# Language-model tower: embedding, attention, bidirectional Mamba and a feed-forward block

A Trainium2 kernel in raw Bass, and a series of changes to it. Each change is traced through the code, then its result is given.

The kernel runs in phases, each a block in which the five engines have their own instruction streams and meet only through semaphores, most of which start at `ONE`. The attention phase handles G = 8 groups of HG = 4 heads in NC = 4 chunks of CH = 512 queries. PE computes scores and value products, ACT takes exponentials into `probs`, DVE finds the row maxima, and the negated maxima are transposed, copied to `neg_rows` and stored into `q_st` by the sync queue, so that the score matmul subtracts them. `attention_out` loads the row sums, inverts them, stores them to `inv_scr`, and reads them back broadcast to scale the attention output before projection and normalization. `mamba` loads its weights, projects, convolves and scans along the sequence, and `mamba_out_and_ffn` adds the two directions and the feed-forward part.

## The inputs

The reference program's inputs, by name, type and shape:

~~~text
x: int32 [2, 2048]
L0_tok_emb: float32 [8000, 256]
L0_tok_wq: float32 [256, 256]
L0_tok_bq: float32 [256]
L0_tok_wk: float32 [256, 256]
L0_tok_bk: float32 [256]
L0_tok_wv: float32 [256, 256]
L0_tok_bv: float32 [256]
L0_tok_wo: float32 [256, 256]
L0_tok_bo: float32 [256]
L0_attn_f_in_w: float32 [1024, 256]
L0_attn_f_conv_w: float32 [512, 4]
L0_attn_f_conv_b: float32 [512]
L0_attn_f_xproj_w: float32 [48, 512]
L0_attn_f_dt_w: float32 [512, 16]
L0_attn_f_dt_b: float32 [512]
L0_attn_f_A_log: float32 [512, 16]
L0_attn_f_D: float32 [512]
L0_attn_f_out_w: float32 [256, 512]
L0_attn_b_in_w: float32 [1024, 256]
L0_attn_b_conv_w: float32 [512, 4]
L0_attn_b_conv_b: float32 [512]
L0_attn_b_xproj_w: float32 [48, 512]
L0_attn_b_dt_w: float32 [512, 16]
L0_attn_b_dt_b: float32 [512]
L0_attn_b_A_log: float32 [512, 16]
L0_attn_b_D: float32 [512]
L0_attn_b_out_w: float32 [256, 512]
L0_ffn_U1: float32 [256, 64]
L0_ffn_V1: float32 [64, 1024]
L0_ffn_b1: float32 [1024]
L0_ffn_U2: float32 [1024, 64]
L0_ffn_V2: float32 [64, 256]
L0_ffn_b2: float32 [256]
~~~

## The kernel

This version passes the check below. Parts that the changes do not touch are left out, as marked.

~~~python
import concourse.bass as bass
from concourse import mybir
from contextlib import ExitStack, contextmanager
import numpy as np
FP32 = mybir.dt.float32
BF16 = mybir.dt.bfloat16
I32 = mybir.dt.int32
U32 = mybir.dt.uint32
ALU = mybir.AluOpType
ACT = mybir.ActivationFunctionType
AX = mybir.AxisListType
P = 128
B, S, D = 2, 2048, 256
T = B * S
VOCAB = 8000
H, DK = 16, 16
HG = 4
G = B * H // HG
PARTS = 3
Q_PART = [0, 0, 1, 1, 0, 2, 1]
K_PART = [0, 1, 0, 1, 2, 0, 2]
KQ = DK * len(Q_PART)
KQM = KQ + PARTS
CH = 512
NC = S // CH
NT = S // P
KD = D // P
VW = 32
LN_EPS = 1e-5
DI, DS, DC, R = 512, 16, 4, 16
ND = DI // P
TC = 1024
X_B, X_C, X_DT = 0, 32, 64
X_BC = (X_B, X_C)
XPW = X_DT + R
FF, RK = 1024, 64
TWO_BF16_ONES = float(np.array([0x3F803F80], np.uint32).view(np.float32)[0])
ONE = 1
@contextmanager
def semaphores(nc):
    taken = []
    def sem(name, start=ONE):
        taken.append(nc.alloc_semaphore(name=name))
# ... lines 44 to 54 left out
def embed_and_project(nc, sem, x, emb, weights, biases, q_scr, k_scr, v_all):
    with ExitStack() as ctx:
        def sb(name, shape, dt):
            return ctx.enter_context(nc.sbuf_tensor(name, shape, dt))
        def pb(name, shape, dt):
            return ctx.enter_context(nc.psum_tensor(name, shape, dt))
# ... lines 61 to 64 left out
        NI = T // P
# ... lines 66 to 90 left out
        stored = [[sem(f"{n}_stored{p}") for p in range(2)] for n in "qk"]
        def chunks(eng):
            with eng.Fori(0, B) as b:
                with eng.Fori(0, NC // 2) as j:
                    for buf in range(2):
                        yield b, j * 2 + buf, b * NC + j * 2 + buf, buf
        with nc.Block() as block:
            @block.sync
            def _(sp):
                sp.dma_start(ids_i[:, :], x.rearrange("b (n p) -> (b n) p", p=P)).then_inc(ids_in, 16)
                for w, src in zip(w_sb, weights):
                    sp.dma_start(w[:, :, :], src.rearrange("(k p) n -> p k n", p=P)).then_inc(w_in, 16)
                for bc, src in zip(b_col, biases):
                    sp.dma_start(bc[:, :], src.rearrange("(k p) -> p k", p=P),
                                 allow_slow_non_contiguous=True).then_inc(w_in, 16)
                sp.dma_start(bv_row[:, :], biases[2].partition_broadcast(P)).then_inc(w_in, 16)
                for b, c, n, buf in chunks(sp):
                    for a, scr in enumerate((q_scr, k_scr)):
                        sp.wait_ge(parts_ok[a], ONE + n + 1)
                        for i in range(PARTS):
                            dst = scr[i, bass.ds(b, 1), :, bass.ds(c * CH, CH)].rearrange("b (k p) s -> p (b k) s", p=P)
                            sp.dma_start(dst, parts[a][:, buf, i]).then_inc(stored[a][buf], 16)
                for a in range(2):
                    for buf in range(2):
                        sp.wait_ge(stored[a][buf], ONE + 16 * PARTS * B * NC // 2)
            @block.gpsimd
            def _(pool):
                identity(nc.gpsimd, ident[:, :], cleared, ident_ok)
                for b, c, n, buf in chunks(pool):
                    pool.wait_ge(rows_free, ONE + n + 1)
                    pool.wait_ge(ids_ok, ONE + 1)
                    nc.gpsimd.tensor_copy(ids_c[:, buf], ids_t[:, bass.ds(n * 4, 4)]).then_inc(ids_copied, 1)
                    pool.wait_ge(ids_copied, ONE + n + 1)
                    pool.nop(nofuse=True)
                    for t in range(4):
                        nc.gpsimd.indirect_dma_start(
                            rows[:, buf, t], None, emb,
                            bass.IndirectOffsetOnAxis(ids_c[:, buf, t:t + 1], 0)).then_inc(rows_in[buf], 16)
            @block.tensor
            def _(pe):
# ... lines 131 to 162 left out
            def _(act):
                act.wait_ge(w_in, ONE + 96)
                for b, c, n, buf in chunks(act):
                    act.wait_ge(ht_ps, ONE + n + 1)
                    nc.scalar.activation(hT[:, buf], ps_t[:, :, :], ACT.Copy).then_inc(ht_ok, 1)
                    for a in range(2):
                        act.wait_ge(mm_done[a], ONE + n + 1)
                        act.wait_ge(parts_ok[a], ONE + n)
                        for m in range(KD):
                            nc.scalar.activation(full[a][:, m], ps_qk[a][:, m], ACT.Identity,
                                                 bias=b_col[a][:, m:m + 1]).then_inc(full_ok[a], 1)
            @block.vector
            def _(dve):
# ... lines 176 to 186 left out
                for b, c, n, buf in chunks(dve):
# ... lines 188 to 207 left out
                    last.then_inc(v_ok, 1)
def weight_transposes(nc, sem, sb, ident, banks, dirs, win_scr, xp_scr, dtw_scr, ow_scr):
    win = sb("w_in", [P, 2, 2 * DI // P, D], FP32)
    xp = sb("w_xp", [R + 2 * DS, 2, DI], FP32)
# ... lines 212 to 220 left out
    for z in range(2):
# ... lines 222 to 225 left out
        for k in range(ND):
# ... lines 227 to 231 left out
            for m in range(KD):
                blocks.append((ow[:, z, m, cols], P, P, [(ow_t[:, z, k, m * P:(m + 1) * P], 0, P)]))
    def load(eng):
        for z, w in enumerate(dirs):
            eng.dma_start(win[:, z], w["in_w"].rearrange("(m p) k -> p m k", p=P)).then_inc(loaded, 16)
            eng.dma_start(xp[:, z], w["xproj_w"]).then_inc(loaded, 16)
            eng.dma_start(dtw[:, z], w["dt_w"].rearrange("(k p) r -> p k r", p=P)).then_inc(loaded, 16)
            eng.dma_start(ow[:, z], w["out_w"].rearrange("(m p) k -> p m k", p=P)).then_inc(loaded, 16)
    def clear():
        nc.gpsimd.memset(xp_t[:, :, :, :], 0.0).then_inc(pads_ok, 1)
    def transpose(pe, i):
# ... lines 243 to 245 left out
        if i >= len(banks):
            pe.wait_ge(copied, ONE + i - len(banks) + 1)
        nc.tensor.transpose(banks[i % len(banks)][0:cols, 0:rows], src, ident[0:rows, 0:rows]).then_inc(transposed, 1)
    def copy(act, i):
        _, rows, cols, dsts = blocks[i]
# ... lines 251 to 255 left out
        last.then_inc(copied, 1)
    def store(eng):
        eng.wait_ge(copied, ONE + len(blocks))
        for z in range(2):
            eng.dma_start(win_scr[z].rearrange("(k p) m -> p k m", p=P), win_t[:, z]).then_inc(stored, 16)
            eng.dma_start(xp_scr[z], xp_t[:, z]).then_inc(stored, 16)
            eng.dma_start(dtw_scr[z], dtw_t[:, z]).then_inc(stored, 16)
            eng.dma_start(ow_scr[z], ow_t[:, z]).then_inc(stored, 16)
    return load, clear, transpose, copy, store, len(blocks), copied, stored
def attention(nc, sem, q_scr, k_scr, v_all, o_scr, weights):
    with ExitStack() as ctx:
        def sb(name, shape, dt):
            return ctx.enter_context(nc.sbuf_tensor(name, shape, dt))
        def pb(name, shape, dt):
            return ctx.enter_context(nc.psum_tensor(name, shape, dt))
        k_st = sb("a_k", [P, 2, HG, S], BF16)
        q_st = sb("a_q", [P, 2, NC, HG, CH], BF16)
        v_st = sb("a_v", [P, 2, NT, HG, VW], FP32)
        probs = sb("a_probs", [P, 2, HG, CH], FP32)
        o_sb = sb("a_o", [P, 2, CH], FP32)
        ident = sb("a_ident", [P, P], BF16)
        NM = HG * NC
        mx = sb("a_mx", [P, NM, NC], FP32)
        neg = sb("a_neg", [P, NM], FP32)
        neg_rest = sb("a_neg_rest", [P, NM], FP32)
        neg_parts = sb("a_neg_parts", [P, PARTS, NM], BF16)
# ... lines 282 to 304 left out
        BLK = NM * NC
        AHEAD = 2
        NEG = 15
        ITEMS = BLK + 1
# ... lines 309 to 312 left out
        ps_n = ps_m[0:PARTS * NM, NEG % 3].bitcast(BF16)[:, 0:P]
        def groups(eng, body):
            with eng.Fori(0, (G - 2) // 2) as i:
                for buf in range(2):
                    body(i * 2 + buf, buf, False)
            body(G - 2, 0, False)
            body(G - 1, 1, True)
        with nc.Block() as block:
            @block.sync
            def _(sp):
                def load(g, buf, heads=range(HG), parts=range(len(Q_PART))):
                    for h in heads:
                        for stack, scr, part in ((k_st, k_scr, K_PART), (q_st, q_scr, Q_PART)):
                            src = scr.rearrange("a b (g h d) s -> a (b g) h d s", h=HG, d=DK)
                            for i in parts:
                                a = part[i]
                                rows = src[a, bass.ds(g, 1), h].rearrange("g d s -> (g d) s")
                                dst = stack[i * DK:(i + 1) * DK, buf]
                                if stack is k_st:
                                    sp.dma_start(dst[:, h], rows).then_inc(loaded[buf][h], 16)
                                else:
                                    sp.dma_start(dst[:, :, h], rows.rearrange("d (c s) -> d c s", s=CH)
                                                 ).then_inc(loaded[buf][h], 16)
                def store_neg(m, buf, c):
                    sp.wait_ge(neg_t, ONE + m + 1)
                    for i in range(PARTS):
                        dst = q_st[KQ + i:KQ + i + 1, buf, bass.ds(c, 1)].rearrange("a c h (s n) -> a (c h s) n", n=P)
                        sp.dma_start(dst, neg_rows[i * NM:(i + 1) * NM, :]).then_inc(neg_in, 16)
                    sp.wait_ge(neg_in, ONE + 16 * PARTS * (m + 1))
                    sp.nop(nofuse=True)
                first_parts, last_part = range(len(Q_PART) - 1), [len(Q_PART) - 1]
                load(0, 0, [0], first_parts)
                sp.wait_ge(ones_ok, ONE + 1)
                load(0, 0, [0], last_part)
                load(0, 0, range(1, HG))
                store_neg(0, 0, 0)
                sp.wait_ge(ones_ok, ONE + 2)
                load(1, 1)
                def body(g, buf, last):
                    with sp.Fori(1, NC) as c:
                        store_neg(g * NC + c, buf, c)
                    if not last:
                        store_neg(g * NC + NC, 1 - buf, 0)
                        if not (isinstance(g, int) and g == G - 2):
                            sp.wait_ge(scored, ONE + (g + 1) * NC * NT * 2)
                            load(g + 2, buf)
                groups(sp, body)
            @block.gpsimd
            def _(pool):
                nc.gpsimd.memset(v_st[:, :, :, :, :], 0.0).then_inc(consts, 1)
                pool.wait_ge(consts, ONE + 1)
                nc.gpsimd.memset(v_st[:, :, :, :, DK:DK + 1], 1.0).then_inc(consts, 1)
                pool.wait_ge(consts, ONE + 2)
                identity(nc.gpsimd, ident[:, :], a_cleared, a_ident_ok)
# ... lines 367 to 391 left out
                def body(g, buf, last):
                    if not last:
                        pool.wait_ge(pv_done, ONE + g * NC * NT)
                        pool.nop(nofuse=True)
                        stage_v(g + 1, 1 - buf)
                    with pool.Fori(AHEAD, NC if last else NC + AHEAD) as c:
                        split(g * NC + c)
                groups(pool, body)
            @block.tensor
            def _(pe):
                def max_blocks(m, buf, c, first, end, loads=None):
                    for i in range(first, end):
                        h, st, tc = i // 16, i // 4 % 4, i % 4
# ... lines 405 to 418 left out
                def transpose_neg(m, read):
                    pe.wait_ge(neg_split, ONE + m + 1)
                    pe.wait_ge(m_maxed, ONE + read)
                    pe.nop(nofuse=True)
                    nc.tensor.transpose(ps_n, neg_parts[:, :, :].rearrange("p a m -> p (a m)"),
                                        ident[:, :]).then_inc(neg_ps, 1)
                def values(buf, t):
                    for h in range(HG):
                        last = nc.tensor.matmul(ps_o[h * VW:(h + 1) * VW, :], v_st[:, buf, t, h],
                                                probs[:, t % 2, h], start=t == 0, stop=t == NT - 1)
                    last.then_inc(pv_done, 1)
                def chunk(g, buf, c, first, m_buf, m_c, with_neg):
                    e = g * NC + c
                    pe.wait_ge(neg_in, ONE + 16 * PARTS * (e + 1))
                    taken = 0
                    def maximum():
                        nonlocal taken
                        if m_buf is not None:
# ... lines 437 to 439 left out
                    for t in range(NT):
                        maximum()
                        for half in range(2):
                            pe.wait_ge(exped, ONE + e * NT * 2 + t * 2 + half + 1)
                            for i in range(2):
                                last = nc.tensor.matmul(ps_s[half][:, i], k_st[0:KQM, buf, 2 * half + i, t * P:(t + 1) * P],
# ... lines 446 to 451 left out
                        if with_neg and t == 3:
                            if m_buf is None:
                                transpose_neg(e + 1, G * NC * BLK + 2)
                            else:
                                transpose_neg(e + 1, (e + AHEAD) * BLK + NEG)
                        maximum()
                        if t > 0 or not first:
                            pe.wait_ge(exped, ONE + e * NT * 2 + t * 2 + 2)
                            if t == 1:
                                pe.wait_ge(o_copied, ONE + e)
                            values(buf, (t - 1) % NT)
                pe.wait_ge(a_ident_ok, ONE + 1)
                pe.wait_ge(consts, ONE + 2)
                PER_BLOCK = 2
                W_BLOCKS = w_count // PER_BLOCK
                max_blocks(0, 0, 0, 0, BLK - W_BLOCKS, 16 * 2 * len(Q_PART))
                pe.wait_ge(ident32_ok, ONE + 1)
                for i in range(W_BLOCKS):
                    for j in range(PER_BLOCK):
                        w_transpose(pe, PER_BLOCK * i + j)
                    max_blocks(0, 0, 0, BLK - W_BLOCKS + i, BLK - W_BLOCKS + i + 1, 16 * 2 * len(Q_PART))
                max_blocks(1, 0, 1, 0, NEG)
                transpose_neg(0, BLK + NEG)
                max_blocks(1, 0, 1, NEG, BLK)
                pe.wait_ge(w_copied, ONE + w_count)
                def body(g, buf, last):
                    pe.wait_ge(v_staged, ONE + g + 1)
                    pe.nop(nofuse=True)
                    chunk(g, buf, 0, True, buf, AHEAD, True)
                    with pe.Fori(1, NC - AHEAD) as c:
                        chunk(g, buf, c, False, buf, c + AHEAD, True)
                    if last:
                        with pe.Fori(NC - AHEAD, NC - 1) as c:
                            chunk(g, buf, c, False, None, None, True)
                        chunk(g, buf, NC - 1, False, None, None, False)
                    else:
                        with pe.Fori(NC - AHEAD, NC) as c:
                            chunk(g, buf, c, False, 1 - buf, c - (NC - AHEAD), True)
                    pe.wait_ge(exped, ONE + (g * NC + NC) * NT * 2 + 2)
                    values(buf, NT - 1)
                groups(pe, body)
            @block.scalar
            def _(act):
                def copy_neg(m):
                    act.wait_ge(neg_ps, ONE + m + 1)
                    act.wait_ge(neg_in, ONE + 16 * PARTS * m)
                    nc.scalar.activation(neg_rows[:, :], ps_n, ACT.Copy).then_inc(neg_t, 1)
                def copy_out(g, c, e):
                    act.wait_ge(pv_done, ONE + NT * e)
                    act.wait_ge(o_stored, ONE + 16 * HG * (e - 1))
                    nc.scalar.activation(o_sb[:, 0], ps_o[:, :], ACT.Copy).then_inc(o_copied, 1)
                    act.wait_ge(o_copied, ONE + e)
                    for h in range(HG):
                        act.dma_start(o_scr[bass.ds(g, 1), h, :, bass.ds(c * CH, CH)].rearrange("g r s -> (g r) s"),
                                      o_sb[h * VW:h * VW + DK + 1, 0]).then_inc(o_stored, 16)
                def chunk(g, c, first, with_neg):
                    e = g * NC + c
                    for t in range(NT):
                        if with_neg and t == 4:
                            copy_neg(e + 1)
                        if t >= 1 or not first:
                            act.wait_ge(pv_done, ONE + e * NT + t - 1)
                        for half in range(2):
                            act.wait_ge(scored, ONE + e * NT * 2 + t * 2 + half + 1)
                            nc.scalar.activation(probs[:, t % 2, 2 * half:2 * half + 2], ps_s[half][:, :, :], ACT.Exp,
                                                 scale=float(DK) ** -0.5).then_inc(exped, 1)
                        if t == 0 and not first:
                            copy_out(g, c - 1, e)
                act.sem_inc(exped, 2)
                w_load(act)
                for i in range(w_count):
                    w_copy(act, i)
                w_store(act)
                copy_neg(0)
                def body(g, buf, last):
                    chunk(g, 0, True, True)
                    with act.Fori(1, NC - 1 if last else NC) as c:
                        chunk(g, c, False, True)
                    if last:
                        chunk(g, NC - 1, False, False)
                    copy_out(g, NC - 1, g * NC + NC)
                groups(act, body)
                act.wait_ge(o_stored, ONE + 16 * HG * G * NC)
                act.wait_ge(w_stored, ONE + 8 * 16)
            @block.vector
            def _(dve):
                def maxima(m):
                    for i in range(BLK):
                        dve.wait_ge(m_scored, ONE + m * BLK + i + 1)
                        if i == 0:
                            dve.wait_ge(neg_ok, ONE + m)
                        nc.vector.reduce_max(mx[:, i // NC, i % NC:i % NC + 1], bank(i), AX.X).then_inc(m_maxed, 1)
                    dve.wait_ge(m_maxed, ONE + m * BLK + BLK + 2)
                    dve.wait_ge(neg_split, ONE + m)
                    nc.vector.reduce_max(neg[:, :], mx[:, :, :], AX.X, negate=True).then_inc(neg_ok, 1)
                for buf in range(2):
                    nc.vector.memset(k_st[96:128, buf].rearrange("p h s -> p (h s)").bitcast(FP32),
                                     TWO_BF16_ONES).then_inc(ones_ok, 1)
                dve.sem_inc(m_maxed, 2)
                with dve.Fori(0, G * NC) as m:
                    maxima(m)
def normalize(nc, dve, h, stats, mv, std, rstd, xn, sems, n):
# ... lines 554 to 567 left out
    last.then_inc(xn_ok, 1)
def batch_chunks(eng):
    with eng.Fori(0, B) as b:
        with eng.Fori(0, NC // 2) as j:
            for buf in range(2):
                yield b, j * 2 + buf, b * NC + j * 2 + buf, buf
def in_steps(eng, begin, finish):
    chunks = T // CH
    begin(0, 0)
# ... lines 577 to 584 left out
def attention_out(nc, sem, o_scr, inv_scr, wo, bo, h_scr, xn_scr):
    with ExitStack() as ctx:
        def sb(name, shape, dt):
            return ctx.enter_context(nc.sbuf_tensor(name, shape, dt))
        def pb(name, shape, dt):
            return ctx.enter_context(nc.psum_tensor(name, shape, dt))
# ... lines 591 to 611 left out
        eps_ok = sem("o_eps_ok")
        t_ps, t_ok = sem("o_t_ps"), sem("o_t_ok")
        h_stored, x_stored = [sem("o_hs0"), sem("o_hs1")], [sem("o_xs0"), sem("o_xs1")]
        with nc.Block() as block:
            @block.sync
            def _(sp):
                rows = B * H
                for q in range(NC):
                    sp.dma_start(sums[q * rows:(q + 1) * rows, :],
                                 o_scr[:, :, DK, q * CH:(q + 1) * CH].rearrange("g h s -> (g h) s")).then_inc(sums_in, 16)
                sp.dma_start(w[:, :, :], wo.rearrange("(k p) n -> p k n", p=P)).then_inc(w_in, 16)
                sp.dma_start(bias[:, :], bo.partition_broadcast(P)).then_inc(w_in, 16)
                sp.wait_ge(inv_ok, ONE + 1)
                for q in range(NC):
                    sp.dma_start(inv_scr[:, q * CH:(q + 1) * CH], sums[q * rows:(q + 1) * rows, :]).then_inc(inv_stored, 16)
                sp.wait_ge(inv_stored, ONE + 16 * NC)
                heads = P // DK
                for b, c, n, buf in batch_chunks(sp):
                    sp.wait_ge(on_ok, ONE + n - buf)
                    for m in range(KD):
                        src = o_scr.rearrange("(b g) h r s -> b (g h) r s", b=B)[bass.ds(b, 1), m * heads:(m + 1) * heads, :,
                                                                               bass.ds(c * CH, CH)]
                        src = src.rearrange("b h r s -> (b h) r s")
                        sp.dma_start(o_in[:, buf, m], src[:, 0:DK]).then_inc(in_ok[buf], 16)
                        scale = inv_scr.rearrange("(b h) s -> b h s", b=B)[bass.ds(b, 1), m * heads:(m + 1) * heads,
                                                                           bass.ds(c * CH, CH)]
                        sp.dma_start(inv[:, buf, m], scale.rearrange("b h s -> (b h) s")[:, None, :]
                                     .to_broadcast([heads, DK, CH])).then_inc(in_ok[buf], 16)
            @block.gpsimd
            def _(pool):
                identity(nc.gpsimd, ident[:, :], cleared, ident_ok)
                nc.gpsimd.memset(eps[:, :], LN_EPS).then_inc(eps_ok, 1)
            @block.tensor
            def _(pe):
                pe.wait_ge(w_in, ONE + 32)
                pe.wait_ge(ident_ok, ONE + 1)
                def transposes(n, buf):
                    pe.wait_ge(xn_ok, ONE + n + 1)
                    pe.wait_ge(t_ok, ONE + n - buf)
                    for t in range(4):
                        for k in range(KD):
                            last = nc.tensor.transpose(ps_t[:, buf, k, t * P:(t + 1) * P], xn[:, buf, t, k * P:(k + 1) * P],
                                                       ident[:, :])
                    last.then_inc(t_ps, 1)
                def project(n, buf):
                    pe.wait_ge(on_ok, ONE + n + 1)
                    pe.wait_ge(h_ok, ONE + n - buf)
                    for t in range(4):
                        for k in range(KD):
                            last = nc.tensor.matmul(ps_h[:, buf, t], o_n[:, buf, k, t * P:(t + 1) * P], w[:, k],
                                                    start=k == 0, stop=k == KD - 1)
                    last.then_inc(h_ps, 1)
                in_steps(pe, project, transposes)
            @block.scalar
            def _(act):
                act.wait_ge(eps_ok, ONE + 1)
                for b, c, n, buf in batch_chunks(act):
                    act.wait_ge(mv_ok, ONE + n + 1)
                    nc.scalar.activation(std[:, :], mv[:, :, 1], ACT.Sqrt, bias=eps[:, :]).then_inc(std_ok, 1)
                    act.wait_ge(t_ps, ONE + n + 1)
                    act.wait_ge(x_stored[buf], ONE + (n - buf) * 8)
                    nc.scalar.activation(xt[:, buf], ps_t[:, buf], ACT.Copy).then_inc(t_ok, 1)
                    act.dma_start(h_scr[bass.ds(n * 4, 4)].rearrange("t p d -> p t d"), h[:, buf]).then_inc(h_stored[buf], 16)
                    act.wait_ge(t_ok, ONE + n + 1)
                    act.dma_start(xn_scr[bass.ds(b, 1), :, bass.ds(c * CH, CH)].rearrange("b (k p) s -> p (b k) s", p=P),
                                  xt[:, buf]).then_inc(x_stored[buf], 16)
                for buf in range(2):
                    act.wait_ge(h_stored[buf], ONE + 16 * B * NC // 2)
                    act.wait_ge(x_stored[buf], ONE + 16 * B * NC // 2)
            @block.vector
            def _(dve):
                def scale(n, buf):
                    dve.wait_ge(in_ok[buf], ONE + (n - buf) * 32 + 64)
                    dve.wait_ge(h_ps, ONE + n - buf)
                    nc.vector.tensor_tensor(o_n[:, buf], o_in[:, buf], inv[:, buf], ALU.mult).then_inc(on_ok, 1)
                def norm(n, buf):
                    dve.wait_ge(h_ps, ONE + n + 1)
                    dve.wait_ge(h_stored[buf], ONE + (n - buf) * 8)
                    nc.vector.tensor_tensor(h[:, buf], ps_h[:, buf], bias[:, None, :].to_broadcast([P, 4, D]),
                                            ALU.add).then_inc(h_ok, 1)
                    dve.wait_ge(h_ok, ONE + n + 1)
                    dve.wait_ge(t_ps, ONE + n - buf)
                    normalize(nc, dve, h[:, buf], stats, mv, std[:, :], rstd[:, :], xn[:, buf], (step, mv_ok, std_ok, xn_ok), n)
                dve.wait_ge(sums_in, ONE + 16 * NC)
                nc.vector.reciprocal(sums[:, :], sums[:, :]).then_inc(inv_ok, 1)
                dve.wait_ge(w_in, ONE + 32)
                in_steps(dve, scale, norm)
def mamba(nc, sem, tag, backward, w, win_scr, xp_scr, dtw_scr, xn_scr, y_scr):
    with ExitStack() as ctx:
        def sb(name, shape, dt):
            return ctx.enter_context(nc.sbuf_tensor(tag + name, shape, dt))
        def pb(name, shape, dt):
            return ctx.enter_context(nc.psum_tensor(tag + name, shape, dt))
        def sem_(name):
            return sem(tag + name)
        win = sb("win", [P, KD, 2 * DI], FP32)
# ... lines 708 to 722 left out
        PAD = DC - 1
        XH = S + PAD + 1
# ... lines 725 to 746 left out
        hs = carve([4, TC])
        ps_y = pb("ps_y", [P, 2, TC], FP32)
        ps_bc = [pb(f"ps_bc{i}", [P, TC], FP32) for i in range(2)]
        NH = TC // CH
        w_in, cleared, ident_ok = sem_("w_in"), sem_("cleared"), sem_("ident_ok")
        sel_step, sel_ok, a_step = sem_("sel_step"), sem_("sel_ok"), sem_("a_step")
        win_in = [sem_("win_x_in"), sem_("win_z_in")]
        xn_in = [sem_(f"xn_in{c}") for c in range(NC)]
        up_ps, up_ok = sem_("up_ps"), sem_("up_ok")
        pad_ok, conv_step, conv_ok, xc_ok = sem_("pad_ok"), sem_("conv_step"), sem_("conv_ok"), sem_("xc_ok")
        xp_ps, dt_ok, part1, rest_ok = sem_("xp_ps"), sem_("dt_ok"), sem_("part1"), sem_("rest_ok")
        part2, part3 = sem_("part2"), sem_("part3")
        bc_in = [sem_("bc_in0"), sem_("bc_in1")]
# ... lines 760 to 769 left out
        NCP = ND // 2
        NTC = S // TC
        STEPS = NTC * DS
        TILES = 2 * STEPS
        PER_TC = 2 * DS
        ORDER = list(range(NC))[::-1] if backward else list(range(NC))
        UPS = 2 * ND * NC
        def when(tc):
            return (NTC - 1) - tc if backward else tc
        def pairs(eng, body):
            def of_batch(b):
                with eng.Fori(0, NCP) as dp:
                    body(b * NCP + dp, dp)
            return of_batch
        def span(tile, dp, i, tc):
            return tile[:, bass.ds(dp * 2 + i, 1), when(tc) * TC:(when(tc) + 1) * TC].rearrange("p a s -> p (a s)")
        with nc.Block() as block:
            @block.sync
            def _(sp):
                for half in range(2):
                    sp.dma_start(win[:, :, half * DI:(half + 1) * DI],
                                 win_scr[:, half * DI:(half + 1) * DI].rearrange("(k p) m -> p k m", p=P)).then_inc(win_in[half], 16)
                sp.dma_start(conv_w[:, :, :], w["conv_w"].rearrange("(k p) c -> p k c", p=P)).then_inc(w_in, 16)
                for i, name in enumerate(("conv_b", "dt_b", "D")):
                    sp.dma_start(cols[:, i], w[name].rearrange("(k p) -> p k", p=P),
                                 allow_slow_non_contiguous=True).then_inc(w_in, 16)
                sp.dma_start(a_log[:, :, :], w["A_log"].rearrange("(k p) n -> p k n", p=P)).then_inc(w_in, 16)
                sp.dma_start(wxp[:, :, :], xp_scr).then_inc(w_in, 16)
                sp.dma_start(wdt[:, :], dtw_scr).then_inc(w_in, 16)
                with sp.Fori(0, B) as b:
                    for p, c in enumerate(ORDER):
                        sp.wait_ge(part3, ONE + b * NC + p + 1)
                        for i in range(PARTS):
                            for j in range(2):
                                sp.dma_start(bc_parts[i * DS:(i + 1) * DS, j, c * CH:(c + 1) * CH],
                                             split[X_BC[j]:X_BC[j] + DS, p % 2, i]).then_inc(bc_in[p % 2], 16)
                    with sp.Fori(0, NCP) as dp:
                        for tc in range(NTC):
                            sp.wait_ge(y_ok, ONE + (b * NCP + dp) * NTC * 2 + 2 * tc + 3)
                            steps = slice(when(tc) * TC, (when(tc) + 1) * TC)
                            sp.dma_start(y_scr[bass.ds(b, 1), bass.ds(dp * 2 * P, 2 * P), steps]
                                         .rearrange("b (k p) s -> p (b k) s", p=P),
                                         zs[:, bass.ds(dp * 2, 2), steps]).then_inc(stored, 16)
                sp.wait_ge(stored, ONE + 16 * B * NCP * NTC)
            @block.gpsimd
# ... lines 815 to 826 left out
                def body(pair, dp):
                    for k in range(TILES):
                        m = k // 2
                        pool.wait_ge(bc_ok[1], ONE + pair * STEPS + m + 1)
                        pool.wait_ge(h_ok, ONE + pair * TILES + k + 1)
                        nc.gpsimd.tensor_tensor(da[:, k % 4], hs[:, k % 4], bc[:, m % 2, 1], ALU.mult).then_inc(g_ok, 1)
# ... lines 833 to 841 left out
            def _(pe):
# ... lines 843 to 901 left out
                    pe.wait_ge(dt_ok, ONE + b * NC + p + 1)
                    for dt in range(ND):
                        if p:
                            pe.wait_ge(dl_relu, ONE + (b * NC + p - 1) * ND + dt + 1)
                        nc.tensor.matmul(ps_y[:, dt // NH, (dt % NH) * CH:(dt % NH + 1) * CH], wdt[:, dt * P:(dt + 1) * P],
                                         dt_in[0:R, p % 2], start=True, stop=True).then_inc(dl_ps, 1)
                pe.wait_ge(win_in[0], ONE + 16)
                pe.sem_inc(summed, 4)
                with pe.Fori(0, B) as b:
                    pe.wait_ge(y_ok, ONE + b * NCP * NTC * 2 + 1)
                    for m in range(2 * ND):
                        if m == ND:
                            pe.wait_ge(win_in[1], ONE + 16)
                        up(b, m)
                    pe.wait_ge(w_in, ONE + 7 * 16)
                    pe.wait_ge(xc_ok, ONE + ND * (b + 1))
                    project(b, 0)
                    project(b, 1)
                    pe.wait_ge(up_ok, ONE + (b + 1) * UPS + 4)
# ... lines 921 to 933 left out
            def _(act):
                act.sem_inc(up_ok, 4)
                def copy(pair, m, j, used):
# ... lines 937 to 939 left out
                    act.wait_ge(used, ONE + pair * TILES + 2 * m + 2)
                    nc.scalar.activation(bc[:, m % 2, j], ps_bc[j][:, :], ACT.Copy).then_inc(bc_ok[j], 1)
                def body(pair, dp):
                    act.wait_ge(da_ok, ONE + pair * TILES)
                    act.nop(nofuse=True)
                    nc.scalar.activation(a_cur[:, :, :], a_log[:, bass.ds(dp * 2, 2), :], ACT.Exp).then_inc(a_step, 1)
                    act.wait_ge(a_step, ONE + pair + 1)
                    nc.scalar.activation(a_cur[:, :, :], a_cur[:, :, :], ACT.Copy, scale=-1.0).then_inc(acur_ok, 1)
                    copy(pair, 0, 0, u_ok)
                    act.wait_ge(acur_ok, ONE + pair + 1)
                    for k in range(TILES):
                        m, i = divmod(k, 2)
                        act.wait_ge(summed, ONE + pair * TILES + k + 1)
                        act.nop(nofuse=True)
                        nc.scalar.activation(da[:, k % 4], span(delta, dp, i, m // DS), ACT.Exp,
                                             scale=a_cur[:, i, m % DS:m % DS + 1]).then_inc(da_ok, 1)
                        if i == 0:
                            copy(pair, m, 1, g_ok)
                            copy(pair, m + 1, 0, u_ok)
# ... lines 959 to 961 left out
                def take_x(b, dt):
                    for c in range(NC):
# ... lines 964 to 966 left out
                        off = (0 if backward else PAD) + c * CH
                        nc.scalar.activation(xh[:, dt % 2, off:off + CH], bank(c), ACT.Copy).then_inc(up_ok, 1)
                def take_z(b, dt):
                    for c in range(NC):
# ... lines 971 to 985 left out
                with act.Fori(0, B) as b:
# ... lines 987 to 1004 left out
                    for p in range(NC):
# ... lines 1006 to 1009 left out
                        bank_p = slice(p % 2 * CH, (p % 2 + 1) * CH)
                        nc.scalar.activation(dt_in[0:R, p % 2], ps_bc[0][X_DT:X_DT + R, bank_p], ACT.Copy).then_inc(dt_ok, 1)
                        nc.scalar.activation(split[0:X_DT - 16, p % 2, 0], ps_bc[0][0:X_DT - 16, bank_p], ACT.Copy).then_inc(part1, 1)
                        if p:
                            delta_logs(b, p - 1)
                        act.wait_ge(rest_ok, ONE + b * NC + p + 1)
                        nc.scalar.activation(split[0:X_DT - 16, p % 2, 1], rest[0:X_DT - 16, :], ACT.Copy).then_inc(part2, 1)
                    delta_logs(b, NC - 1)
                    act.wait_ge(dl_sum, ONE + (b + 1) * NC)
                    stage_b(b)
            @block.vector
            def _(dve):
# ... lines 1022 to 1025 left out
                def body(pair, dp):
                    first = pair * TILES
                    def inputs(k):
# ... lines 1029 to 1031 left out
                        if i == 0:
                            dve.wait_ge(bc_ok[0], ONE + pair * STEPS + m + 1)
                        dve.wait_ge(g_ok, ONE + first + k + 1)
                        if i == 0 and 2 <= m < DS + 2:
                            dve.wait_ge(carry_ok, ONE + pair * DS + m - 1)
# ... lines 1037 to 1039 left out
                    def scan(k):
                        m, i = divmod(k, 2)
                        tc, n = divmod(m, DS)
                        dve.wait_ge(da_ok, ONE + first + k + 1)
                        dve.wait_ge(u_ok, ONE + first + k + 3)
                        rev = slice(None, None, -1) if backward else slice(None)
                        nc.vector.tensor_tensor_scan(hs[:, k % 4, rev], da[:, k % 4, rev], hs[:, k % 4, rev],
                                                     carry[:, n, i:i + 1] if tc else 0.0, ALU.mult, ALU.add
                                                     ).then_inc(h_ok, 1)
                    def keep(m):
                        if 0 <= m < DS:
                            dve.wait_ge(h_ok, ONE + first + 2 * m + 2)
                            end = 0 if backward else TC - 1
                            k = 2 * m % 4
                            nc.vector.tensor_copy(carry[:, m, :], hs[:, k:k + 2, end]).then_inc(carry_ok, 1)
                    def gate(tc, i):
                        dve.wait_ge(summed, ONE + first + tc * PER_TC + PER_TC + 4 - 1 + i)
                        nc.vector.tensor_tensor(span(zs, dp, i, tc), ps_y[:, i], span(zs, dp, i, tc), ALU.mult
                                                ).then_inc(y_ok, 1)
# ... lines 1059 to 1071 left out
                GATE_AT = 1
# ... lines 1073 to 1082 left out
                with dve.Fori(0, B) as b:
# ... lines 1084 to 1086 left out
                    for dt in range(ND):
                        dve.wait_ge(up_ok, ONE + b * UPS + (dt + 1) * NC + 4)
                        for tap in range(DC):
# ... lines 1090 to 1094 left out
                            else:
                                dve.wait_ge(conv_step, ONE + (b * ND + dt) * (DC - 1) + tap)
                                nc.vector.scalar_tensor_tensor(out=xc[:, dt], in0=src, scalar=conv_w[:, dt, tap:tap + 1],
                                                               in1=xc[:, dt], op0=ALU.mult, op1=ALU.add
                                                               ).then_inc(conv_ok if tap == DC - 1 else conv_step, 1)
                    for p in range(NC):
                        dve.wait_ge(part1, ONE + b * NC + p + 1)
# ... lines 1102 to 1118 left out
def mamba_out_and_ffn(nc, sem, y_scr, ow_scr, h_scr, u1, v1, b1, u2, v2, b2, out):
    NF = FF // P
    NY = 2 * DI // P
    NCH = T // CH
    with ExitStack() as ctx:
        def sb(name, shape, dt):
            return ctx.enter_context(nc.sbuf_tensor("ffn_" + name, shape, dt))
        def pb(name, shape, dt):
            return ctx.enter_context(nc.psum_tensor("ffn_" + name, shape, dt))
# ... lines 1128 to 1168 left out
        with nc.Block() as block:
            @block.sync
            def _(sp):
                for z in range(2):
                    sp.dma_start(wo[:, z * ND:(z + 1) * ND], ow_scr[z]).then_inc(wo_in, 16)
                for b, c, n, buf in batch_chunks(sp):
                    sp.wait_ge(h_ps, ONE + n - buf)
                    sp.wait_ge(hb_ok, ONE + n - buf)
                    for z in range(2):
                        sp.dma_start(y[:, buf, z * ND:(z + 1) * ND],
                                     y_scr[z, bass.ds(b, 1), :, bass.ds(c * CH, CH)].rearrange("b (k p) s -> p (b k) s", p=P)
                                     ).then_inc(y_in[buf], 16)
                    sp.dma_start(h[:, buf], h_scr[bass.ds(n * 4, 4)].rearrange("t p d -> p t d")).then_inc(y_in[buf], 16)
            @block.gpsimd
            def _(pool):
                identity(nc.gpsimd, ident[:, :], cleared, ident_ok)
                nc.gpsimd.memset(eps[:, :], LN_EPS).then_inc(eps_ok, 1)
# ... lines 1186 to 1237 left out
            def _(act):
# ... lines 1239 to 1244 left out
                def body(n, buf, last_chunk):
                    act.wait_ge(p_ps, ONE + n + 1)
                    nc.scalar.activation(pt[:, :], ps_pq[:, :], ACT.Copy).then_inc(p_ok, 1)
                    for m in range(NF):
                        if m == ROOT_AT and not last_chunk:
                            root(n + 1)
                        act.wait_ge(g_ps, ONE + n * NF + m + 1)
                        nc.scalar.activation(hid[:, buf, m], ps_g[m % 2][:, :], ACT.Gelu_apprx_tanh,
                                             bias=bias1[:, m:m + 1]).then_inc(g_ok, 1)
                    act.wait_ge(q_ps, ONE + n + 1)
                    nc.scalar.activation(qt[:, :], ps_pq[:, :], ACT.Copy).then_inc(q_ok, 1)
                    if not last_chunk:
                        copy_t(n + 1)
                    act.wait_ge(res_ok, ONE + n + 1)
                    act.dma_start(out[bass.ds(n * 4, 4)].rearrange("t p d -> p t d"), res[:, buf]).then_inc(stored[buf], 16)
                ROOT_AT = 3
# ... lines 1261 to 1289 left out
                def body(n, buf, last_chunk):
                    if not last_chunk:
                        norm(n + 1, 1 - buf)
                    finish(n, buf)
# ... lines 1294 to 1296 left out
def lm_tower(nc, a, out):
    def scratch(name, shape, dt):
        return nc.dram_tensor(name, shape, dt, kind="Internal").ap()
# ... lines 1300 to 1312 left out
    with nc.sbuf_tensor("v_all", [P, B, H // HG, NT, HG * DK], FP32) as v_all:
# ... lines 1314 to 1327 left out
def kernel(**inputs):
# ... lines 1329 to 1332 left out
    for name, value in inputs.items():
        value = np.ascontiguousarray(value)
        arrays[f"in_{name}_dram"] = value
        args[name] = nc.dram_tensor(f"in_{name}_dram", value.shape, mybir.dt.from_np(value.dtype), kind="ExternalInput").ap()
    out = nc.dram_tensor("out_0_dram", (B, S, D), FP32, kind="ExternalOutput").ap()
# ... lines 1338 to 1341 left out
~~~

## The check

Each version is built for the chip and then run in the instruction-level simulator with its race detector on. The run must end, and the outputs must be finite and agree with the reference within bounds. A version can fail by a data race (a PSUM bank conflict among them), a semaphore race, a deadlock, NaN or inf, wrong values, a read of memory that it has not written, or a refusal by the build. The simulator fills memory that was never written with NaN and refuses most reads of bytes that still belong to an earlier tile.

## Change 1, to the kernel above

This one passes the check and is taken as given; some later changes start from it.

~~~diff
--- before.py
+++ after.py
@@ -317,6 +317,12 @@
                     body(i * 2 + buf, buf, False)
             body(G - 2, 0, False)
             body(G - 1, 1, True)
+        def groups_first(eng, body):
+            body(0, 0, True, False)
+            with eng.Fori(0, (G - 2) // 2) as i:
+                body(i * 2 + 1, 1, False, False)
+                body(i * 2 + 2, 0, False, False)
+            body(G - 1, 1, False, True)
         with nc.Block() as block:
             @block.sync
             def _(sp):
@@ -348,6 +354,11 @@
                 store_neg(0, 0, 0)
                 sp.wait_ge(ones_ok, ONE + 2)
                 load(1, 1)
+                def store_out(g, c):
+                    sp.wait_ge(o_copied, ONE + g * NC + c + 1)
+                    for h in range(HG):
+                        sp.dma_start(o_scr[bass.ds(g, 1), h, :, bass.ds(c * CH, CH)].rearrange("g r s -> (g r) s"),
+                                     o_sb[h * VW:h * VW + DK + 1, :]).then_inc(o_stored, 16)
                 def body(g, buf, last):
                     with sp.Fori(1, NC) as c:
                         store_neg(g * NC + c, buf, c)
~~~

## Change 2, to the kernel above

~~~diff
--- before.py
+++ after.py
@@ -750,7 +750,7 @@
         NH = TC // CH
         w_in, cleared, ident_ok = sem_("w_in"), sem_("cleared"), sem_("ident_ok")
         sel_step, sel_ok, a_step = sem_("sel_step"), sem_("sel_ok"), sem_("a_step")
-        win_in = [sem_("win_x_in"), sem_("win_z_in")]
+        win_in = sem_("win_in")
         xn_in = [sem_(f"xn_in{c}") for c in range(NC)]
         up_ps, up_ok = sem_("up_ps"), sem_("up_ok")
         pad_ok, conv_step, conv_ok, xc_ok = sem_("pad_ok"), sem_("conv_step"), sem_("conv_ok"), sem_("xc_ok")
@@ -788,7 +788,7 @@
             def _(sp):
                 for half in range(2):
                     sp.dma_start(win[:, :, half * DI:(half + 1) * DI],
-                                 win_scr[:, half * DI:(half + 1) * DI].rearrange("(k p) m -> p k m", p=P)).then_inc(win_in[half], 16)
+                                 win_scr[:, half * DI:(half + 1) * DI].rearrange("(k p) m -> p k m", p=P)).then_inc(win_in, 16)
                 sp.dma_start(conv_w[:, :, :], w["conv_w"].rearrange("(k p) c -> p k c", p=P)).then_inc(w_in, 16)
                 for i, name in enumerate(("conv_b", "dt_b", "D")):
                     sp.dma_start(cols[:, i], w[name].rearrange("(k p) -> p k", p=P),
@@ -905,13 +905,13 @@
                             pe.wait_ge(dl_relu, ONE + (b * NC + p - 1) * ND + dt + 1)
                         nc.tensor.matmul(ps_y[:, dt // NH, (dt % NH) * CH:(dt % NH + 1) * CH], wdt[:, dt * P:(dt + 1) * P],
                                          dt_in[0:R, p % 2], start=True, stop=True).then_inc(dl_ps, 1)
-                pe.wait_ge(win_in[0], ONE + 16)
+                pe.wait_ge(win_in, ONE + 16)
                 pe.sem_inc(summed, 4)
                 with pe.Fori(0, B) as b:
                     pe.wait_ge(y_ok, ONE + b * NCP * NTC * 2 + 1)
                     for m in range(2 * ND):
                         if m == ND:
-                            pe.wait_ge(win_in[1], ONE + 16)
+                            pe.wait_ge(win_in, ONE + 32)
                         up(b, m)
                     pe.wait_ge(w_in, ONE + 7 * 16)
                     pe.wait_ge(xc_ok, ONE + ND * (b + 1))
~~~

The change replaces the two semaphores of `win_in` in `mamba` with one that both weight loads increment, and the tensor engine waits on it for 16 and then 32. Two things are to be checked: whether `win_in` at `ONE + 32` means that both halves of `win` have landed, and whether `win_in` at `ONE + 16` means that the whole first half has landed.

Both halves of `win` are loaded by `sp.dma_start(win[:, :, half * DI:(half + 1) * DI],` on the sync queue, one directly after the other with no wait between them. Each load adds 16 to `win_in`, 32 together. `pe.wait_ge(win_in, ONE + 32)` therefore needs every increment of both loads, and it does mean that both halves have landed.

`pe.wait_ge(win_in, ONE + 16)` is satisfied by any 16 of those 32 increments. The Trainium skill's page on DMA says that the 16 of a transfer that runs on 16 engines is one increment per DMA engine, that the engines finish independently, and that two transfers in flight on one semaphore can fill each other's count.

Each load spans 128 partitions and so runs on 16 engines. If eight engines have finished their shares of both loads and the other eight have finished neither, the count is 8 × 2 = 16. The wait passes and PE goes on to `up(b, m)` for m = 0 while 64 partitions of the first half are still missing. Such a read takes stale weights on a chip as well.

Verdict: it fails with a semaphore race.

Result: the version failed with a semaphore race.

~~~text
SemaphoreRace: PE (I-10798) waits for semaphore $106 f_win_in >= 17, which can be met by SP (I-10193) (incremented it to 1), SP (I-10236) (incremented it to 17) and also by SP (I-10193) (incremented it to 1), SP (I-10237) (incremented it to 33): on hardware the wait may pass after either.
~~~

## Change 3, on top of change 1

~~~diff
--- before.py
+++ after.py
@@ -272,7 +272,7 @@
         q_st = sb("a_q", [P, 2, NC, HG, CH], BF16)
         v_st = sb("a_v", [P, 2, NT, HG, VW], FP32)
         probs = sb("a_probs", [P, 2, HG, CH], FP32)
-        o_sb = sb("a_o", [P, 2, CH], FP32)
+        o_sb = sb("a_o", [P, CH], FP32)
         ident = sb("a_ident", [P, P], BF16)
         NM = HG * NC
         mx = sb("a_mx", [P, NM, NC], FP32)
@@ -362,12 +362,16 @@
                 def body(g, buf, last):
                     with sp.Fori(1, NC) as c:
                         store_neg(g * NC + c, buf, c)
+                        store_out(g, c - 1)
                     if not last:
                         store_neg(g * NC + NC, 1 - buf, 0)
+                    store_out(g, NC - 1)
+                    if not last:
                         if not (isinstance(g, int) and g == G - 2):
                             sp.wait_ge(scored, ONE + (g + 1) * NC * NT * 2)
                             load(g + 2, buf)
                 groups(sp, body)
+                sp.wait_ge(o_stored, ONE + 16 * HG * G * NC)
             @block.gpsimd
             def _(pool):
                 nc.gpsimd.memset(v_st[:, :, :, :, :], 0.0).then_inc(consts, 1)
@@ -438,7 +442,7 @@
                         last = nc.tensor.matmul(ps_o[h * VW:(h + 1) * VW, :], v_st[:, buf, t, h],
                                                 probs[:, t % 2, h], start=t == 0, stop=t == NT - 1)
                     last.then_inc(pv_done, 1)
-                def chunk(g, buf, c, first, m_buf, m_c, with_neg):
+                def chunk(g, buf, c, v_buf, m_buf, m_c, with_neg):
                     e = g * NC + c
                     pe.wait_ge(neg_in, ONE + 16 * PARTS * (e + 1))
                     taken = 0
@@ -466,11 +470,11 @@
                             else:
                                 transpose_neg(e + 1, (e + AHEAD) * BLK + NEG)
                         maximum()
-                        if t > 0 or not first:
+                        if t > 0 or v_buf is not None:
                             pe.wait_ge(exped, ONE + e * NT * 2 + t * 2 + 2)
                             if t == 1:
                                 pe.wait_ge(o_copied, ONE + e)
-                            values(buf, (t - 1) % NT)
+                            values(v_buf if t == 0 else buf, (t - 1) % NT)
                 pe.wait_ge(a_ident_ok, ONE + 1)
                 pe.wait_ge(consts, ONE + 2)
                 PER_BLOCK = 2
@@ -485,36 +489,32 @@
                 transpose_neg(0, BLK + NEG)
                 max_blocks(1, 0, 1, NEG, BLK)
                 pe.wait_ge(w_copied, ONE + w_count)
-                def body(g, buf, last):
+                def body(g, buf, first, last):
                     pe.wait_ge(v_staged, ONE + g + 1)
                     pe.nop(nofuse=True)
-                    chunk(g, buf, 0, True, buf, AHEAD, True)
+                    chunk(g, buf, 0, None if first else 1 - buf, buf, AHEAD, True)
                     with pe.Fori(1, NC - AHEAD) as c:
-                        chunk(g, buf, c, False, buf, c + AHEAD, True)
+                        chunk(g, buf, c, buf, buf, c + AHEAD, True)
                     if last:
                         with pe.Fori(NC - AHEAD, NC - 1) as c:
-                            chunk(g, buf, c, False, None, None, True)
-                        chunk(g, buf, NC - 1, False, None, None, False)
+                            chunk(g, buf, c, buf, None, None, True)
+                        chunk(g, buf, NC - 1, buf, None, None, False)
                     else:
                         with pe.Fori(NC - AHEAD, NC) as c:
-                            chunk(g, buf, c, False, 1 - buf, c - (NC - AHEAD), True)
-                    pe.wait_ge(exped, ONE + (g * NC + NC) * NT * 2 + 2)
-                    values(buf, NT - 1)
-                groups(pe, body)
+                            chunk(g, buf, c, buf, 1 - buf, c - (NC - AHEAD), True)
+                groups_first(pe, body)
+                pe.wait_ge(exped, ONE + G * NC * NT * 2 + 2)
+                values(1, NT - 1)
             @block.scalar
             def _(act):
                 def copy_neg(m):
                     act.wait_ge(neg_ps, ONE + m + 1)
                     act.wait_ge(neg_in, ONE + 16 * PARTS * m)
                     nc.scalar.activation(neg_rows[:, :], ps_n, ACT.Copy).then_inc(neg_t, 1)
-                def copy_out(g, c, e):
+                def copy_out(e):
                     act.wait_ge(pv_done, ONE + NT * e)
                     act.wait_ge(o_stored, ONE + 16 * HG * (e - 1))
-                    nc.scalar.activation(o_sb[:, 0], ps_o[:, :], ACT.Copy).then_inc(o_copied, 1)
-                    act.wait_ge(o_copied, ONE + e)
-                    for h in range(HG):
-                        act.dma_start(o_scr[bass.ds(g, 1), h, :, bass.ds(c * CH, CH)].rearrange("g r s -> (g r) s"),
-                                      o_sb[h * VW:h * VW + DK + 1, 0]).then_inc(o_stored, 16)
+                    nc.scalar.activation(o_sb[:, :], ps_o[:, :], ACT.Copy).then_inc(o_copied, 1)
                 def chunk(g, c, first, with_neg):
                     e = g * NC + c
                     for t in range(NT):
@@ -523,26 +523,27 @@
                         if t >= 1 or not first:
                             act.wait_ge(pv_done, ONE + e * NT + t - 1)
                         for half in range(2):
+                            if with_neg and t == 3 and half == 1:
+                                copy_neg(e + 1)
                             act.wait_ge(scored, ONE + e * NT * 2 + t * 2 + half + 1)
                             nc.scalar.activation(probs[:, t % 2, 2 * half:2 * half + 2], ps_s[half][:, :, :], ACT.Exp,
                                                  scale=float(DK) ** -0.5).then_inc(exped, 1)
                         if t == 0 and not first:
-                            copy_out(g, c - 1, e)
+                            copy_out(e)
                 act.sem_inc(exped, 2)
                 w_load(act)
                 for i in range(w_count):
                     w_copy(act, i)
                 w_store(act)
                 copy_neg(0)
-                def body(g, buf, last):
-                    chunk(g, 0, True, True)
+                def body(g, buf, first, last):
+                    chunk(g, 0, first, True)
                     with act.Fori(1, NC - 1 if last else NC) as c:
                         chunk(g, c, False, True)
                     if last:
                         chunk(g, NC - 1, False, False)
-                    copy_out(g, NC - 1, g * NC + NC)
-                groups(act, body)
-                act.wait_ge(o_stored, ONE + 16 * HG * G * NC)
+                groups_first(act, body)
+                copy_out(G * NC)
                 act.wait_ge(w_stored, ONE + 8 * 16)
             @block.vector
             def _(dve):
~~~

The change moves the output stores to the sync queue through `store_out`, makes `o_sb` single-buffered, carries each group's last `values` into the next group, and adds a `copy_neg` call at `t == 3`. Two things are to be checked: whether each `copy_neg` write of `neg_rows` and its `neg_t` increment pair with one `store_neg`, and whether `v_st` keeps the old group until its carried `values` finish.

`copy_neg(m)` waits for `neg_ps` at ONE + m + 1 and `neg_in` at ONE + 48m, writes all of `neg_rows` and adds 1 to `neg_t`. Chunk e now calls it with e + 1 twice: under `if with_neg and t == 3 and half == 1:` and again under the kept `if with_neg and t == 4:`. In chunk 0 both calls have m = 1 and await ONE + 2 and ONE + 48, counts the first call has already seen. Between them ACT waits only on `scored`, which PE raises. No wait covers completion of the first write, so the second write of `neg_rows` is unordered against it.

The pairing breaks too: `neg_t` stands at ONE + 3 after chunk 0, which lets `store_neg(2)` store the rows of m = 1. That needs the second call's increment, so the double write is met first.

`stage_v(g + 1, 1 - buf)` waits for `pv_done` at ONE + 64g. The carried `values` of group g − 1 is number 64g, so `v_st` holds. The kernel has a race on `neg_rows`.

Verdict: it fails with a data race.

Result: the version failed with a data race.

~~~text
RaceCondition: Single-core race (core 0)
WRITE(a_neg_rows) without proper synchronization with prior op WRITE(a_neg_rows) which is Activation instruction #145, but this WRITE is only synchronized with Activation instructions through #143.
Prior Instruction I-7913 : ACT Activation wait:S[neg_in]>=49 out=[dt.bfloat16@a_neg_rows_set:[[128, 48], [1, 128]]] in=[dt.bfloat16@a_ps_m_set:[[3072, 48], [1, 128]], 0, 1, 0] func=ActivationFunctionType.Copy  update:S[neg_t]++1
Current Instruction I-7918 : ACT Activation wait:S[neg_in]>=49 out=[dt.bfloat16@a_neg_rows_set:[[128, 48], [1, 128]]] in=[dt.bfloat16@a_ps_m_set:[[3072, 48], [1, 128]], 0, 1, 0] func=ActivationFunctionType.Copy  update:S[neg_t]++1
~~~

## Change 4, on top of change 1

~~~diff
--- before.py
+++ after.py
@@ -272,7 +272,7 @@
         q_st = sb("a_q", [P, 2, NC, HG, CH], BF16)
         v_st = sb("a_v", [P, 2, NT, HG, VW], FP32)
         probs = sb("a_probs", [P, 2, HG, CH], FP32)
-        o_sb = sb("a_o", [P, 2, CH], FP32)
+        o_sb = sb("a_o", [P, CH], FP32)
         ident = sb("a_ident", [P, P], BF16)
         NM = HG * NC
         mx = sb("a_mx", [P, NM, NC], FP32)
@@ -362,12 +362,16 @@
                 def body(g, buf, last):
                     with sp.Fori(1, NC) as c:
                         store_neg(g * NC + c, buf, c)
+                        store_out(g, c - 1)
                     if not last:
                         store_neg(g * NC + NC, 1 - buf, 0)
+                    store_out(g, NC - 1)
+                    if not last:
                         if not (isinstance(g, int) and g == G - 2):
                             sp.wait_ge(scored, ONE + (g + 1) * NC * NT * 2)
                             load(g + 2, buf)
                 groups(sp, body)
+                sp.wait_ge(o_stored, ONE + 16 * HG * G * NC)
             @block.gpsimd
             def _(pool):
                 nc.gpsimd.memset(v_st[:, :, :, :, :], 0.0).then_inc(consts, 1)
@@ -438,7 +442,7 @@
                         last = nc.tensor.matmul(ps_o[h * VW:(h + 1) * VW, :], v_st[:, buf, t, h],
                                                 probs[:, t % 2, h], start=t == 0, stop=t == NT - 1)
                     last.then_inc(pv_done, 1)
-                def chunk(g, buf, c, first, m_buf, m_c, with_neg):
+                def chunk(g, buf, c, v_buf, m_buf, m_c, with_neg):
                     e = g * NC + c
                     pe.wait_ge(neg_in, ONE + 16 * PARTS * (e + 1))
                     taken = 0
@@ -466,11 +470,11 @@
                             else:
                                 transpose_neg(e + 1, (e + AHEAD) * BLK + NEG)
                         maximum()
-                        if t > 0 or not first:
+                        if t > 0 or v_buf is not None:
                             pe.wait_ge(exped, ONE + e * NT * 2 + t * 2 + 2)
                             if t == 1:
                                 pe.wait_ge(o_copied, ONE + e)
-                            values(buf, (t - 1) % NT)
+                            values(v_buf if t == 0 else buf, (t - 1) % NT)
                 pe.wait_ge(a_ident_ok, ONE + 1)
                 pe.wait_ge(consts, ONE + 2)
                 PER_BLOCK = 2
@@ -485,64 +489,59 @@
                 transpose_neg(0, BLK + NEG)
                 max_blocks(1, 0, 1, NEG, BLK)
                 pe.wait_ge(w_copied, ONE + w_count)
-                def body(g, buf, last):
+                def body(g, buf, first, last):
                     pe.wait_ge(v_staged, ONE + g + 1)
                     pe.nop(nofuse=True)
-                    chunk(g, buf, 0, True, buf, AHEAD, True)
+                    chunk(g, buf, 0, None if first else 1 - buf, buf, AHEAD, True)
                     with pe.Fori(1, NC - AHEAD) as c:
-                        chunk(g, buf, c, False, buf, c + AHEAD, True)
+                        chunk(g, buf, c, buf, buf, c + AHEAD, True)
                     if last:
                         with pe.Fori(NC - AHEAD, NC - 1) as c:
-                            chunk(g, buf, c, False, None, None, True)
-                        chunk(g, buf, NC - 1, False, None, None, False)
+                            chunk(g, buf, c, buf, None, None, True)
+                        chunk(g, buf, NC - 1, buf, None, None, False)
                     else:
                         with pe.Fori(NC - AHEAD, NC) as c:
-                            chunk(g, buf, c, False, 1 - buf, c - (NC - AHEAD), True)
-                    pe.wait_ge(exped, ONE + (g * NC + NC) * NT * 2 + 2)
-                    values(buf, NT - 1)
-                groups(pe, body)
+                            chunk(g, buf, c, buf, 1 - buf, c - (NC - AHEAD), True)
+                groups_first(pe, body)
+                pe.wait_ge(exped, ONE + G * NC * NT * 2 + 2)
+                values(1, NT - 1)
             @block.scalar
             def _(act):
                 def copy_neg(m):
                     act.wait_ge(neg_ps, ONE + m + 1)
                     act.wait_ge(neg_in, ONE + 16 * PARTS * m)
                     nc.scalar.activation(neg_rows[:, :], ps_n, ACT.Copy).then_inc(neg_t, 1)
-                def copy_out(g, c, e):
+                def copy_out(e):
                     act.wait_ge(pv_done, ONE + NT * e)
                     act.wait_ge(o_stored, ONE + 16 * HG * (e - 1))
-                    nc.scalar.activation(o_sb[:, 0], ps_o[:, :], ACT.Copy).then_inc(o_copied, 1)
-                    act.wait_ge(o_copied, ONE + e)
-                    for h in range(HG):
-                        act.dma_start(o_scr[bass.ds(g, 1), h, :, bass.ds(c * CH, CH)].rearrange("g r s -> (g r) s"),
-                                      o_sb[h * VW:h * VW + DK + 1, 0]).then_inc(o_stored, 16)
+                    nc.scalar.activation(o_sb[:, :], ps_o[:, :], ACT.Copy).then_inc(o_copied, 1)
                 def chunk(g, c, first, with_neg):
                     e = g * NC + c
                     for t in range(NT):
-                        if with_neg and t == 4:
-                            copy_neg(e + 1)
                         if t >= 1 or not first:
                             act.wait_ge(pv_done, ONE + e * NT + t - 1)
                         for half in range(2):
+                            if with_neg and t == 3 and half == 1:
+                                copy_neg(e + 1)
                             act.wait_ge(scored, ONE + e * NT * 2 + t * 2 + half + 1)
                             nc.scalar.activation(probs[:, t % 2, 2 * half:2 * half + 2], ps_s[half][:, :, :], ACT.Exp,
                                                  scale=float(DK) ** -0.5).then_inc(exped, 1)
                         if t == 0 and not first:
-                            copy_out(g, c - 1, e)
+                            copy_out(e)
                 act.sem_inc(exped, 2)
                 w_load(act)
                 for i in range(w_count):
                     w_copy(act, i)
                 w_store(act)
                 copy_neg(0)
-                def body(g, buf, last):
-                    chunk(g, 0, True, True)
+                def body(g, buf, first, last):
+                    chunk(g, 0, first, True)
                     with act.Fori(1, NC - 1 if last else NC) as c:
                         chunk(g, c, False, True)
                     if last:
                         chunk(g, NC - 1, False, False)
-                    copy_out(g, NC - 1, g * NC + NC)
-                groups(act, body)
-                act.wait_ge(o_stored, ONE + 16 * HG * G * NC)
+                groups_first(act, body)
+                copy_out(G * NC)
                 act.wait_ge(w_stored, ONE + 8 * 16)
             @block.vector
             def _(dve):
~~~

The change moves output stores to the sync queue, makes `o_sb` single-buffered, carries each group's last `values` into the next group, and moves `copy_neg` to the second half of `t == 3`. Two things are to be checked: whether `neg_ps` can reach the count `copy_neg` awaits without that chunk's later `exped` increments, and whether `o_stored` and `o_copied` keep `copy_out` and `store_out` apart on `o_sb`.

ACT adds 2 to `exped` at the start and 1 per half, so before `copy_neg(e + 1)` at `t == 3 and half == 1` the count reaches ONE + 32e + 9. PE issues `transpose_neg(e + 1, ...)` in its own `t == 3`, after score waits that end at ONE + 32e + 8 and a `values` wait at ONE + 32e + 6. The transpose itself waits on `neg_split` and `m_maxed`. `maxima`, which raises `m_maxed`, waits on `m_scored`, `neg_ok`, `m_maxed` and `neg_split`. The pool's body, which runs `split`, first waits, except in the last group, on `pv_done` at ONE + 64g, met by the carried `values` at `t == 0` of chunk 4g; the same wait keeps `stage_v` off the old `v_st`. So `neg_ps` reaches ONE + e + 2 with the second exponential of that step still to come.

`copy_out(E)` writes `o_sb` and raises `o_copied` to ONE + E. The `store_out` of chunk E − 1 awaits exactly that, then issues HG = 4 stores of 16. `copy_out(E + 1)` awaits `o_stored` at ONE + 64E, every increment of those four, so copy and stores alternate on one buffer.

The queues also agree in order. SP runs `store_out` of chunk e before `store_neg(e + 2)`, and ACT in chunk e + 1 runs `copy_out(e + 1)` at `t == 0`, before `copy_neg(e + 2)` at `t == 3`.

Verdict: it passes the check.

Result: the version passed the check.

## Change 5, on top of change 4

~~~diff
--- before.py
+++ after.py
@@ -625,16 +625,8 @@
         with nc.Block() as block:
             @block.sync
             def _(sp):
-                rows = B * H
-                for q in range(NC):
-                    sp.dma_start(sums[q * rows:(q + 1) * rows, :],
-                                 o_scr[:, :, DK, q * CH:(q + 1) * CH].rearrange("g h s -> (g h) s")).then_inc(sums_in, 16)
                 sp.dma_start(w[:, :, :], wo.rearrange("(k p) n -> p k n", p=P)).then_inc(w_in, 16)
                 sp.dma_start(bias[:, :], bo.partition_broadcast(P)).then_inc(w_in, 16)
-                sp.wait_ge(inv_ok, ONE + 1)
-                for q in range(NC):
-                    sp.dma_start(inv_scr[:, q * CH:(q + 1) * CH], sums[q * rows:(q + 1) * rows, :]).then_inc(inv_stored, 16)
-                sp.wait_ge(inv_stored, ONE + 16 * NC)
                 heads = P // DK
                 for b, c, n, buf in batch_chunks(sp):
                     sp.wait_ge(on_ok, ONE + n - buf)
@@ -643,6 +635,8 @@
                                                                                bass.ds(c * CH, CH)]
                         src = src.rearrange("b h r s -> (b h) r s")
                         sp.dma_start(o_in[:, buf, m], src[:, 0:DK]).then_inc(in_ok[buf], 16)
+                    sp.wait_ge(inv_stored, ONE + 16 * NC)
+                    for m in range(KD):
                         scale = inv_scr.rearrange("(b h) s -> b h s", b=B)[bass.ds(b, 1), m * heads:(m + 1) * heads,
                                                                            bass.ds(c * CH, CH)]
                         sp.dma_start(inv[:, buf, m], scale.rearrange("b h s -> (b h) s")[:, None, :]
@@ -674,6 +668,13 @@
                 in_steps(pe, project, transposes)
             @block.scalar
             def _(act):
+                rows = B * H
+                for q in range(NC):
+                    act.dma_start(sums[q * rows:(q + 1) * rows, :],
+                                  o_scr[:, :, DK, q * CH:(q + 1) * CH].rearrange("g h s -> (g h) s")).then_inc(sums_in, 16)
+                act.wait_ge(inv_ok, ONE + 1)
+                for q in range(NC):
+                    act.dma_start(inv_scr[:, q * CH:(q + 1) * CH], sums[q * rows:(q + 1) * rows, :]).then_inc(inv_stored, 16)
                 act.wait_ge(eps_ok, ONE + 1)
                 for b, c, n, buf in batch_chunks(act):
                     act.wait_ge(mv_ok, ONE + n + 1)
~~~

The change moves the loads of `sums` and the stores to `inv_scr` from the sync queue to the scalar queue, and places the sync wait on `inv_stored` after the `o_in` loads. Two things are to be checked: whether every sync read of `inv_scr` follows the landing of all scalar-queue stores to it, and whether the waits on `sums_in`, `inv_ok` and `inv_stored` can all be met in the new order.

ACT stores `sums` to `inv_scr` in NC = 4 transfers, each adding 16 to `inv_stored`, 64 together. In every chunk SP passes `sp.wait_ge(inv_stored, ONE + 16 * NC)` before the loop that loads `inv[:, buf, m]` from `inv_scr`. That count needs all increments of all four stores, and the Trainium skill's page on DMA says the full increment means the data has landed. Every read of `inv_scr` is behind that wait.

ACT's four loads of `sums` come first in its block, with no wait before them, so `sums_in` reaches ONE + 64. They read `o_scr`, whose stores SP awaits through `o_stored` at the end of its attention stream; in the first kernel ACT held that wait and SP made these loads, so the kernel relied on the end of a block to join the engines before this change too. DVE's `dve.wait_ge(sums_in, ONE + 16 * NC)` passes, and the reciprocal raises `inv_ok` to ONE + 1. ACT then issues the four stores, and `inv_stored` reaches ONE + 64. No step of this chain waits on SP.

SP meanwhile issues `w`, `bias` and, since `on_ok` is awaited at ONE + 0 for n = 0, the first `o_in` loads. Each chunk still adds 2 × 16 for `o_in` and 2 × 16 for `inv` to `in_ok[buf]`, the 64 that `scale` awaits, and `inv_stored` keeps its value for later chunks.

Verdict: it passes the check.

Result: the version passed the check.
